# Finer interleaving of context quantisation with layer norm, query quantisation and x1 updates across ScalarE, VectorE and TensorE

A Trainium2 kernel in raw Bass, reviewed for correctness before it was run.

## The reference

~~~python
import numpy as np
import jax
import jax.numpy as jnp
def _softmax(x, axis=-1):
    return jax.nn.softmax(x, axis=axis)
def _gelu(x):
    return jax.nn.gelu(x, approximate=True)
def _silu(x):
    return jax.nn.silu(x)
def _sigmoid(x):
    return jax.nn.sigmoid(x)
def _layernorm(x, axis=-1, eps=1e-05):
    m = jnp.mean(x, axis=axis, keepdims=True)
    v = jnp.var(x, axis=axis, keepdims=True)
    return (x - m) / jnp.sqrt(v + eps)
def _scatter_add(tgt, idx, src, axis=0):
    return tgt.at[idx].add(src)
def _segment_sum(src, seg, n):
    return jax.ops.segment_sum(src, seg, n)
kernel_name = 'mk_perceiver_d1_seqx_r2_a2e981'
def setup_inputs(seed: int=0):
    np.random.seed(seed)
    _w = jnp.asarray
    def _rec_inputs():
        import jax
        import jax.numpy as jnp
        _rk = jax.random.key(seed)
        x = -0.000125 + 0.9999 * jax.random.normal(jax.random.fold_in(_rk, 1), (2, 128, 2048), jnp.float32)
        _lenS = 128 - jax.random.randint(jax.random.fold_in(_rk, 7), (2,), 0, max(1, 128 // 4) + 1, jnp.int32)
        _lenS2 = 2048 - jax.random.randint(jax.random.fold_in(_rk, 8), (2,), 0, max(1, 2048 // 4) + 1, jnp.int32)
        _ctx_4096P = jax.random.normal(jax.random.fold_in(_rk, 11), (2, 16, 2048), jnp.float32)
        _ctx_4096c = jax.random.dirichlet(jax.random.fold_in(_rk, 511), 0.3 * jnp.ones((16,), jnp.float32), (2, 2048))
        _ctx_4096t = jnp.einsum('bsk,bkd->bsd', _ctx_4096c, _ctx_4096P)
        _ctx_4096t = _ctx_4096t * jax.lax.rsqrt(jnp.mean(jnp.square(_ctx_4096t)) + 1e-12) * 0.953939
        ctx_4096 = -5.72187e-05 + 0.999849 * (_ctx_4096t + 0.3 * jax.random.normal(jax.random.fold_in(_rk, 611), (2, 2048, 2048), jnp.float32))
        return (x, ctx_4096)
    x, ctx_4096 = _rec_inputs()
    def _L0_xattn_setup():
        import jax, jax.numpy as jnp
        import numpy as np
        QMIN = 0.0
        QMAX = 255.0
        def fake_quant(x, scale, zp):
            s = scale.reshape(())
            z = zp.reshape(())
            q = jnp.clip(jnp.round(x / s + z), QMIN, QMAX)
            return (q - z) * s
        key = jax.random.key(seed)
        k1, k2 = jax.random.split(key)
        B, M, K, N = (4, 1024, 2048, 2048)
        x1 = jax.random.normal(k1, (B, M, K), dtype=jnp.float32)
        x2 = jax.random.normal(k2, (B, K, N), dtype=jnp.float32)
        x1_scale = jnp.full((1,), 8.0 / 255.0, dtype=jnp.float32)
        x1_zp = jnp.full((1,), 128.0, dtype=jnp.float32)
        x2_scale = jnp.full((1,), 8.0 / 255.0, dtype=jnp.float32)
        x2_zp = jnp.full((1,), 128.0, dtype=jnp.float32)
        return {'x1': x1, 'x2': x2, 'x1_scale': x1_scale, 'x1_zp': x1_zp, 'x2_scale': x2_scale, 'x2_zp': x2_zp}
    _L0_xattn_all = _L0_xattn_setup()
    _L0_xattn_in = {k: v for k, v in _L0_xattn_all.items() if k in ('x1_scale', 'x1_zp', 'x2_scale', 'x2_zp')}
    del _L0_xattn_all
    def _L0_attn_setup():
        import jax, jax.numpy as jnp
        import numpy as np
        HEADS = 32
        key = jax.random.key(seed)
        ks = jax.random.split(key, 5)
        H = 2048
        B, S = (2, 1024)
        w_scale = 1.0 / np.sqrt(H)
        return {'x': jax.random.normal(ks[0], (B, S, H), dtype=jnp.float32), 'attn_qkvw': jax.random.normal(ks[1], (H, 3 * H), dtype=jnp.float32) * w_scale, 'attn_qkvb': jax.random.normal(ks[2], (3 * H,), dtype=jnp.float32) * 0.02, 'attn_ow': jax.random.normal(ks[3], (H, H), dtype=jnp.float32) * w_scale, 'attn_ob': jax.random.normal(ks[4], (H,), dtype=jnp.float32) * 0.02}
    _L0_attn_all = _L0_attn_setup()
    _L0_attn_in = {k: v for k, v in _L0_attn_all.items() if k in ('attn_qkvw', 'attn_qkvb', 'attn_ow', 'attn_ob')}
    del _L0_attn_all
    def _L0_ffn_setup():
        import jax, jax.numpy as jnp
        import numpy as np
        R = 16
        NUM_EXPERTS = 8
        TOP_K = 2
        LORA_ALPHA = 32
        SCALING = LORA_ALPHA / R
        key = jax.random.key(seed)
        ks = jax.random.split(key, 6)
        d_in, d_out = (2048, 2048)
        x = jax.random.normal(ks[0], (4, 1024, d_in), dtype=jnp.float32)
        W_base = jax.random.normal(ks[1], (d_out, d_in), dtype=jnp.float32) * 0.02
        b_base = jax.random.normal(ks[2], (d_out,), dtype=jnp.float32) * 0.02
        W_router = jax.random.normal(ks[3], (NUM_EXPERTS, d_in), dtype=jnp.float32) * 0.01
        A = jax.random.normal(ks[4], (NUM_EXPERTS, R, d_in), dtype=jnp.float32) * 0.02
        B = jax.random.normal(ks[5], (NUM_EXPERTS, d_out, R), dtype=jnp.float32) * 0.02
        return {'x': x, 'W_base': W_base, 'b_base': b_base, 'W_router': W_router, 'A': A, 'B': B}
    _L0_ffn_all = _L0_ffn_setup()
    _L0_ffn_in = {k: v for k, v in _L0_ffn_all.items() if k in ('W_base', 'b_base', 'W_router', 'A', 'B')}
    del _L0_ffn_all
    return {'x': x, 'ctx_4096': ctx_4096, 'L0_xattn_x1_scale': _L0_xattn_in['x1_scale'], 'L0_xattn_x1_zp': _L0_xattn_in['x1_zp'], 'L0_xattn_x2_scale': _L0_xattn_in['x2_scale'], 'L0_xattn_x2_zp': _L0_xattn_in['x2_zp'], 'L0_attn_attn_qkvw': _L0_attn_in['attn_qkvw'], 'L0_attn_attn_qkvb': _L0_attn_in['attn_qkvb'], 'L0_attn_attn_ow': _L0_attn_in['attn_ow'], 'L0_attn_attn_ob': _L0_attn_in['attn_ob'], 'L0_ffn_W_base': _L0_ffn_in['W_base'], 'L0_ffn_b_base': _L0_ffn_in['b_base'], 'L0_ffn_W_router': _L0_ffn_in['W_router'], 'L0_ffn_A': _L0_ffn_in['A'], 'L0_ffn_B': _L0_ffn_in['B']}
def reference(x, ctx_4096, L0_xattn_x1_scale, L0_xattn_x1_zp, L0_xattn_x2_scale, L0_xattn_x2_zp, L0_attn_attn_qkvw, L0_attn_attn_qkvb, L0_attn_attn_ow, L0_attn_attn_ob, L0_ffn_W_base, L0_ffn_b_base, L0_ffn_W_router, L0_ffn_A, L0_ffn_B):
    import jax
    import jax.numpy as jnp
    def _L0_xattn_ref(x1, x2, x1_scale, x1_zp, x2_scale, x2_zp):
        import jax, jax.numpy as jnp
        import numpy as np
        QMIN = 0.0
        QMAX = 255.0
        def fake_quant(x, scale, zp):
            s = scale.reshape(())
            z = zp.reshape(())
            q = jnp.clip(jnp.round(x / s + z), QMIN, QMAX)
            return (q - z) * s
        q1 = fake_quant(x1, x1_scale, x1_zp)
        q2 = fake_quant(x2, x2_scale, x2_zp)
        return jnp.matmul(q1, q2)
    def _L0_attn_ref(x, attn_qkvw, attn_qkvb, attn_ow, attn_ob):
        import jax, jax.numpy as jnp
        import numpy as np
        HEADS = 32
        B, S, H = x.shape
        hd = H // HEADS
        scale = 1.0 / np.sqrt(hd)
        qkv = x @ attn_qkvw + attn_qkvb
        qkv = qkv.reshape(B, S, 3, HEADS, hd)
        q = jnp.transpose(qkv[:, :, 0], (0, 2, 1, 3))
        k = jnp.transpose(qkv[:, :, 1], (0, 2, 1, 3))
        v = jnp.transpose(qkv[:, :, 2], (0, 2, 1, 3))
        scores = jnp.einsum('bhqd,bhkd->bhqk', q, k) * scale
        probs = jax.nn.softmax(scores, axis=-1)
        ctx = jnp.einsum('bhqk,bhkd->bhqd', probs, v)
        ctx = jnp.transpose(ctx, (0, 2, 1, 3)).reshape(B, S, H)
        return ctx @ attn_ow + attn_ob
    def _L0_ffn_ref(x, W_base, b_base, W_router, A, B):
        import jax, jax.numpy as jnp
        import numpy as np
        R = 16
        NUM_EXPERTS = 8
        TOP_K = 2
        LORA_ALPHA = 32
        SCALING = LORA_ALPHA / R
        orig_shape = x.shape
        d_in = x.shape[-1]
        x_flat = x.reshape(-1, d_in)
        logits = x_flat @ W_router.T
        probs = jax.nn.softmax(logits, axis=-1)
        topk_probs, topk_idx = jax.lax.top_k(probs, TOP_K)
        topk_probs = topk_probs / jnp.sum(topk_probs, axis=-1, keepdims=True)
        onehot = jax.nn.one_hot(topk_idx, NUM_EXPERTS, dtype=x.dtype)
        combine = jnp.einsum('nk,nke->ne', topk_probs, onehot)
        h = jnp.einsum('nd,erd->ner', x_flat, A)
        hw = h * combine[:, :, None]
        expert_out = jnp.einsum('ner,eor->no', hw, B) * SCALING
        base_out = x_flat @ W_base.T + b_base
        out = base_out + expert_out
        return out.reshape(*orig_shape[:-1], W_base.shape[0])
    x = x + _L0_xattn_ref(_layernorm(x, axis=-1), ctx_4096, L0_xattn_x1_scale, L0_xattn_x1_zp, L0_xattn_x2_scale, L0_xattn_x2_zp)
    x = x + _L0_attn_ref(_layernorm(x, axis=-1), L0_attn_attn_qkvw, L0_attn_attn_qkvb, L0_attn_attn_ow, L0_attn_attn_ob)
    x = x + _L0_ffn_ref(_layernorm(x, axis=-1), L0_ffn_W_base, L0_ffn_b_base, L0_ffn_W_router, L0_ffn_A, L0_ffn_B)
    return x
_drawn_inputs = setup_inputs
def setup_inputs(seed=0):
    import zlib
    import numpy as np
    out = dict(_drawn_inputs(seed))
    spreads = {}
    factors = {'L0_attn_attn_qkvw': 8.0,
     'L0_attn_attn_qkvb': 8.0,
     'L0_attn_attn_ow': 8.0,
     'L0_attn_attn_ob': 195.606,
     'L0_ffn_b_base': 200.0,
     'L0_ffn_W_router': 8.0,
     'L0_ffn_A': 8.0,
     'L0_ffn_B': 8.0,
     'L0_ffn_W_base': 4.671}
    for name, (base, spread) in spreads.items():
        noise = np.random.default_rng([zlib.crc32(name.encode()), seed]).standard_normal(out[name].shape)
        drawn = base * np.exp(spread * noise) if base else spread * noise
        out[name] = jnp.asarray(drawn.astype(out[name].dtype))
    for name, factor in factors.items():
        out[name] = (out[name] * factor).astype(out[name].dtype)
    return out
~~~

## The kernel before

This version passed the check below.

Parts that the change does not touch are left out, as marked.

~~~python
import concourse.bass as bass
from concourse import mybir
from contextlib import ExitStack
B, T, D = 2, 128, 2048
P = 128
HEADS, HD = 32, 64
EXPERTS, RANK = 8, 16
LORA_SCALING = 32.0 / RANK
EPS = 1e-5
KT = D // P
COLS = 512
CH = D // COLS
PIECES = 4
KP = KT // PIECES
PIECE = KP * COLS
GROUPS = 4
TILES = 4
AW = EXPERTS * RANK + EXPERTS
SCALE = HD ** -0.5
ROUND = 1.5 * 2.0 ** 23
QMAX, QMID = 255.0, 128.0
CTX_PIECES = B * CH * PIECES
CTX_SLOTS = 2 * PIECES
OW0, BASE0, LORA = 12, 16, 17
WEIGHT_CHUNKS = 21
def perceiver_layer(nc, x_in, ctx_pieces, quant_in, qkv_pieces, qk_bias_in, v_bias_in, ow_pieces, ob_in,
                    base_pieces, base_bias_in, aw_pieces, expert_b_in, out):
    fp32, f32r, bf16, u32 = mybir.dt.float32, mybir.dt.float32r, mybir.dt.bfloat16, mybir.dt.uint32
    ALU = mybir.AluOpType
    ACT = mybir.ActivationFunctionType
    AX = mybir.AxisListType
    ctx = ExitStack()
    with ctx:
        def sb(name, shape, dt=fp32):
            return ctx.enter_context(nc.sbuf_tensor(name, shape, dt))
        def sem(name):
            return ctx.enter_context(nc.semaphore(name))
# ... lines 38 to 43 left out
        with nc.sbuf_tensor("ctx_raw", [P, CTX_SLOTS, PIECE], fp32) as ctx_raw:
# ... lines 45 to 52 left out
        xq = group[:, 2, :].bitcast(bf16)
        soft = sb("soft", [P, 4, COLS])
        probs = soft[:, 0:2, :]
        probsT = soft[:, 2:4, :]
# ... lines 57 to 61 left out
        rows = sb("rows", [P, 2, D])
        ctx_q = rows[:, :, :].rearrange("p a n -> p (a n)").bitcast(bf16).rearrange(
            "p (s n) -> p s n", s=PIECES)
        expert_b = rows[:, 1, :]
        col_term = sb("col_term", [P, COLS])
        ident = sb("ident", [P, P])
        ident_bf = sb("ident_bf", [P, P], bf16)
# ... lines 69 to 74 left out
        row_sum = sb("row_sum", [P, B])
        stats = sb("stats", [P, B, CH, 6])
        mean_var = sb("mean_var", [P, B, 2])
        var_eps, root, inv_root, better, rstd, xq_scale, xq_bias = (sb(n, [P, B]) for n in (
# ... lines 79 to 85 left out
        top_idf = sb("top_idf", [P, B, EXPERTS])
        route_max, route_sum, route_inv, top2_sum, top2_inv = (sb(n, [P, B]) for n in (
            "route_max", "route_sum", "route_inv", "top2_sum", "top2_inv"))
        top2_weight = sb("top2_weight", [P, B, 2])
        ps = ctx.enter_context(nc.psum_tensor("ps", [P, 8, COLS], fp32))
        SET_A, SET_B = 0, 2
        SCORES, PROBST, ATT = 4, 6, 7
        x_in_done = [sem(f"x_in_done{b}") for b in range(B)]
        quant_in_done = sem("quant_in_done")
        qk_bias_done = sem("qk_bias_done")
        ctx_in = [sem(f"ctx_in{s}") for s in range(CTX_SLOTS)]
        weights_in = [sem(f"weights_in{j}") for j in range(PIECES)]
        row_in = [sem(f"row_in{i}") for i in range(2)]
        constants = sem("constants")
        ident_zero = sem("ident_zero")
        setup = sem("setup")
        quant_ready = sem("quant_ready")
        root_arg, root_done = sem("root_arg"), sem("root_done")
        xq_affine = sem("xq_affine")
        xq_scaled = sem("xq_scaled")
        xq_ready = sem("xq_ready")
        xq_summed = sem("xq_summed")
        xq_turned = sem("xq_turned")
        xqT_ready = sem("xqT_ready")
        ctx_scaled = sem("ctx_scaled")
        ctx_rounded = sem("ctx_rounded")
        ctx_quantised = sem("ctx_quantised")
        ctx_used = sem("ctx_used")
        col_ready = sem("col_ready")
        col_added = sem("col_added")
        x1_ready = sem("x1_ready")
        x1_stats = sem("x1_stats")
        normalised = sem("normalised")
        xn_turned = sem("xn_turned")
        xT_hi_ready = sem("xT_hi_ready")
        xT_ready = sem("xT_ready")
        w_hi_ready = sem("w_hi_ready")
        w_ready = sem("w_ready")
        w_used = sem("w_used")
        m0_done = sem("m0_done")
        qk_stored = sem("qk_stored")
        v_stored = sem("v_stored")
        scored = sem("scored")
        max_ready, neg_max_ready = sem("max_ready"), sem("neg_max_ready")
        exp_ready = sem("exp_ready")
        inv_sum_ready = sem("inv_sum_ready")
        probs_ready = sem("probs_ready")
        probs_turned = sem("probs_turned")
        probsT_ready = sem("probsT_ready")
        att_done = sem("att_done")
        att_hi_ready = sem("att_hi_ready")
        att_ready = sem("att_ready")
        bias_added = sem("bias_added")
        x2_ready = sem("x2_ready")
        x2_stats = sem("x2_stats")
        h_part_ready = sem("h_part_ready")
        h_ready = sem("h_ready")
        route_exps = sem("route_exps")
        route_arg = sem("route_arg")
# ... lines 145 to 151 left out
        block = ctx.enter_context(nc.Block())
        def ctx_slot(c, j):
            return c % 2 * PIECES + j
        def ctx_bank(n):
            return SET_A if n % 2 else SET_B
        def columns(n):
            return bass.ds(n * COLS, COLS)
        @block.sync
        def _(sp):
            sp.dma_start(quant[:, :], quant_in.partition_broadcast(P)).then_inc(quant_in_done, 16)
            sp.dma_start(x[:, 0, :], x_in[0, :, :]).then_inc(x_in_done[0], 16)
            def ctx_piece(c, slot):
                sp.dma_start(ctx_raw[:, slot, :], ctx_pieces[c, slot % PIECES, :, :]).then_inc(ctx_in[slot], 16)
            for slot in range(PIECES):
                ctx_piece(0, slot)
            sp.dma_start(x[:, 1, :], x_in[1, :, :]).then_inc(x_in_done[1], 16)
            for slot in range(PIECES, CTX_SLOTS):
                ctx_piece(1, slot)
            sp.dma_start(qk_bias[:, :], qk_bias_in).then_inc(qk_bias_done, 16)
            with sp.Fori(1, B * CH // 2) as pair:
                for slot in range(CTX_SLOTS):
                    sp.wait_ge(ctx_rounded, (pair - 1) * CTX_SLOTS + slot + 1)
                    ctx_piece(2 * pair + slot // PIECES, slot)
            def weight_piece(source, c, w, j):
# ... lines 176 to 193 left out
            for c in range(CH):
                for b in range(B):
                    sp.wait_ge(out_ready, 2 * c + b + 1)
                    sp.dma_start(out[b, :, c * COLS:(c + 1) * COLS], x[:, b, c * COLS:(c + 1) * COLS])\
                      .then_inc(stored, 16)
            sp.wait_ge(stored, 16 * CH * B)
        @block.gpsimd
        def _(pool):
# ... lines 202 to 211 left out
            for b in range(B):
                for n in range(CH):
                    pool.wait_ge(col_ready, b * CH + n + 1)
                    pool.tensor_tensor(col_term[:, :], col_term[:, :], x[:, b, columns(n)], ALU.add)\
                        .then_inc(col_added, 1)
            pool.wait_ge(ctx_used, CTX_PIECES)
            pool.dma_start(rows[:, 0, :], v_bias_in.partition_broadcast(P)).then_inc(row_in[0], 16)
            pool.dma_start(rows[:, 1, :], ob_in.partition_broadcast(P)).then_inc(row_in[1], 16)
# ... lines 220 to 232 left out
        def _(act):
            def ln_root(k, b):
                act.wait_ge(root_arg, k)
                act.activation(root[:, b:b + 1], var_eps[:, b:b + 1], ACT.Sqrt).then_inc(root_done, 1)
            def xq_scale_shift(b):
                act.wait_ge(xq_affine, b + 1)
                if b:
                    act.wait_ge(xq_summed, b)
                act.activation(xn, x[:, b, :], ACT.Identity, scale=xq_scale[:, b:b + 1],
                               bias=xq_bias[:, b:b + 1]).then_inc(xq_scaled, 1)
            def xq_sums(b):
                act.wait_ge(xq_ready, b + 1)
                act.activation(xn, xq, ACT.Copy, accum_out=row_sum[:, b:b + 1]).then_inc(xq_summed, 1)
            def xq_copies(b):
                for i in range(2):
                    act.wait_ge(xq_turned, 2 * b + i + 1)
                    act.activation(xqT[:, b, 8 * i:8 * i + 8, :].rearrange("p k t -> p (k t)"),
                                   ps[:, 4 + 2 * b + i, :].bitcast(bf16), ACT.Copy).then_inc(xqT_ready, 1)
            def ctx_scale(c, j):
                part = ctx_raw[:, ctx_slot(c, j), :]
                act.wait_ge(ctx_in[ctx_slot(c, j)], 16 * (c // 2 + 1))
                act.activation(part, part, ACT.Identity, scale=inv_s2[:, 0:1],
                               bias=quant[:, 3:4]).then_inc(ctx_scaled, 1)
            def ctx_columns(b, n):
                c = b * CH + n
                act.wait_ge(ctx_used, PIECES * (c + 1))
                if not (b == 0 and isinstance(n, int) and n == 0):
                    act.wait_ge(x1_ready, c)
                act.activation(col_term[:, :], ps[:, ctx_bank(n) + 1, :], ACT.Identity, scale=col_scale[:, 0:1],
                               bias=row_term[:, b:b + 1]).then_inc(col_ready, 1)
            def xT_round(k, b):
                for i in range(4):
                    act.wait_ge(xn_turned, k + i + 1)
                    act.activation(xT_hi[:, 4 * i:4 * i + 4, b * T:(b + 1) * T],
                                   ps[:, 4 + i, :].rearrange("p (k t) -> p k t", k=4), ACT.Copy)\
                       .then_inc(xT_hi_ready, 1)
            def ctx_scales(c):
                for j in range(PIECES):
                    ctx_scale(c, j)
            ln_root(1, 0)
            xq_scale_shift(0)
            ctx_scale(0, 0)
            ctx_scale(0, 1)
            xq_copies(0)
            ctx_scale(0, 2)
            ctx_scale(0, 3)
            xq_sums(0)
            ctx_scale(1, 0)
            ctx_scale(1, 1)
            ln_root(2, 1)
            ctx_scale(1, 2)
            ctx_scale(1, 3)
            xq_scale_shift(1)
            act.wait_ge(quant_ready, 2)
            ctx_columns(0, 0)
            ctx_scale(2, 0)
            ctx_scale(2, 1)
            xq_sums(1)
            ctx_scale(2, 2)
            ctx_scale(2, 3)
            ctx_columns(0, 1)
            xq_copies(1)
            ctx_scales(3)
            ctx_columns(0, 2)
            ctx_scales(4)
            ctx_columns(0, 3)
            ctx_scales(5)
            ln_root(3, 0)
            act.wait_ge(quant_ready, 3)
            ctx_columns(1, 0)
            ctx_scales(6)
            xT_round(0, 0)
            ctx_columns(1, 1)
            ctx_scales(7)
            def split(w, j, used=None, width=PIECE):
                act.wait_ge(weights_in[j], 16 * (w + 1))
                if used is not None:
                    act.wait_ge(w_used, used)
                if width == PIECE:
                    dst, src = w_hi[:, j, :], raw[:, j, :]
                else:
                    dst = w_hi[:, j, 0:2 * width].rearrange("p (k c) -> p k c", k=KP)[:, :, 0:AW]
                    src = raw[:, j, 0:width].rearrange("p (k c) -> p k c", k=KP)
                act.activation(dst, src, ACT.Copy).then_inc(w_hi_ready, 1)
            def split_next(w, j):
                split(w + 1, j, PIECES * w + j + 1)
            def store_qk(which, g, w, guard=None):
                act.wait_ge(w_used, PIECES * (w + 1))
                if guard is not None:
                    act.wait_ge(*guard)
                dst, first = (qT, SET_A) if which == 0 else (kT, SET_B)
                for t in range(TILES):
                    ins = act.activation(dst[:, t, :], ps[:, first + t // 2, 256 * (t % 2):256 * (t % 2) + 256],
                                         ACT.Identity, bias=qk_bias[:, bass.ds(which * KT + g * TILES + t, 1)])
                ins.then_inc(qk_stored, 1)
            def exps(g, q):
                act.wait_ge(neg_max_ready, 4 * g + q + 1)
                if q >= 2:
                    act.wait_ge(probs_turned, 4 * g + q - 1)
                for t in range(TILES):
                    ins = act.activation(probs[:, q % 2, t * T:(t + 1) * T],
                                         ps[:, SCORES + q % 2, t * T:(t + 1) * T], ACT.Exp, scale=SCALE,
                                         bias=neg_max[:, q, t:t + 1], accum_out=exp_sum[:, q, t:t + 1])
# ... lines 336 to 341 left out
            def att_round(g, b):
                act.wait_ge(att_done, 2 * g + b + 1)
                act.activation(attT_hi[:, bass.ds(g * TILES, TILES), b * T:(b + 1) * T],
                               ps[:, ATT, :].rearrange("p (t n) -> p t n", t=TILES), ACT.Copy)\
                   .then_inc(att_hi_ready, 1)
            act.wait_ge(ctx_rounded, CTX_PIECES - PIECES)
            split(0, 0)
            ctx_columns(1, CH - 2)
            split(0, 1)
            ctx_columns(1, CH - 1)
            split(0, 2)
            ln_root(4, 1)
            split(0, 3)
            xT_round(4, 1)
            act.wait_ge(qk_bias_done, 16)
            for j in range(PIECES):
# ... lines 358 to 401 left out
            split_next(OW0 + 3, 1)
            xT_round(8, 0)
            split_next(OW0 + 3, 2)
            split_next(OW0 + 3, 3)
            ln_root(6, 1)
            xT_round(12, 1)
            for j in range(PIECES):
                split(LORA, j, PIECES * BASE0 + j + 1, width=KP * AW)
# ... lines 410 to 424 left out
        def _(dve):
            steps = [0]
            def step(ins):
                steps[0] += 1
                ins.then_inc(setup, 1)
                dve.wait_ge(setup, steps[0])
            def ln_start(k, b):
                step(dve.bn_aggr(mean_var[:, b, :], stats[:, b, :, :].rearrange("p c s -> p (c s)")))
                dve.tensor_scalar(var_eps[:, b:b + 1], mean_var[:, b, 1:2], EPS, None, ALU.add)\
                   .then_inc(root_arg, 1)
            def ln_finish(k, b):
                dve.wait_ge(root_done, k)
                s = slice(b, b + 1)
                step(dve.reciprocal(inv_root[:, s], root[:, s]))
                step(dve.tensor_scalar(better[:, s], var_eps[:, s], inv_root[:, s], root[:, s], ALU.mult, ALU.add))
                step(dve.tensor_scalar(better[:, s], better[:, s], 0.5, None, ALU.mult))
                step(dve.reciprocal(rstd[:, s], better[:, s]))
            def normalise(b):
                dve.tensor_scalar(xn, x[:, b, :], mean_var[:, b, 0:1], rstd[:, b:b + 1], ALU.subtract, ALU.mult)\
                   .then_inc(normalised, 1)
            def quant_terms():
                dve.wait_ge(quant_in_done, 16)
                dve.reciprocal(inv_s1[:, :], quant[:, 0:1])
                dve.tensor_scalar(off1[:, :], quant[:, 1:2], -1.0, QMID, ALU.mult, ALU.add)
                dve.tensor_scalar(off2[:, :], quant[:, 3:4], -1.0, QMID, ALU.mult, ALU.add)
                step(dve.tensor_tensor(s12[:, :], quant[:, 0:1], quant[:, 2:3], ALU.mult))
                step(dve.tensor_tensor(off12[:, :], s12[:, :], off2[:, :], ALU.mult))
                dve.tensor_tensor(col_scale[:, :], s12[:, :], off1[:, :], ALU.mult)
                dve.reciprocal(inv_s2[:, :], quant[:, 2:3]).then_inc(quant_ready, 1)
            def to_integers(dst, a):
                return dve.tensor_scalar(dst, a, ROUND, ROUND + QMID, ALU.add, ALU.subtract)
            def cut(a):
                return dve.tensor_scalar(a, a, -QMID, QMAX - QMID, ALU.max, ALU.min)
            def ln1_start(b):
                dve.wait_ge(x_in_done[b], 16)
                for n in range(CH):
                    ins = dve.bn_stats(stats[:, b, n, :], x[:, b, n * COLS:(n + 1) * COLS])
                step(ins)
                ln_start(b + 1, b)
            def ln1_affine(b):
                ln_finish(b + 1, b)
                s = slice(b, b + 1)
                step(dve.tensor_scalar(xq_scale[:, s], rstd[:, s], inv_s1[:, 0:1], None, ALU.mult))
                step(dve.tensor_scalar(xq_bias[:, s], xq_scale[:, s], mean_var[:, b, 0:1], -1.0, ALU.mult, ALU.mult))
                dve.tensor_scalar(xq_bias[:, s], xq_bias[:, s], quant[:, 1:2], None, ALU.add).then_inc(xq_affine, 1)
            def ln1_quantise(b):
                dve.wait_ge(xq_scaled, b + 1)
                if b:
                    dve.wait_ge(xq_turned, 2)
                step(to_integers(xq, xn))
                cut(xq).then_inc(xq_ready, 1)
            quant_terms()
            ln1_start(0)
            ln1_affine(0)
            ln1_quantise(0)
            def ctx_round(c, j, first):
                dve.wait_ge(ctx_scaled, PIECES * c + j + 1)
                if not first:
                    dve.wait_ge(ctx_used, PIECES * (c - 1) + j + 1)
                to_integers(ctx_q[:, j, :], ctx_raw[:, ctx_slot(c, j), :]).then_inc(ctx_rounded, 1)
            def ctx_cut(c, j):
                dve.wait_ge(ctx_rounded, PIECES * c + j + 1)
                cut(ctx_q[:, j, :]).then_inc(ctx_quantised, 1)
            def ctx_pair(c, j, first=False):
                ctx_round(c, j, first)
                ctx_round(c, j + 1, first)
                ctx_cut(c, j)
                ctx_cut(c, j + 1)
            def x1_update(b, n):
                c = b * CH + n
                dve.wait_ge(col_added, c + 1)
                dve.scalar_tensor_tensor(out=x[:, b, columns(n)], in0=ps[:, ctx_bank(n), :], scalar=s12[:, 0:1],
                                         in1=col_term[:, :], op0=ALU.mult, op1=ALU.add).then_inc(x1_ready, 1)
                dve.wait_ge(x1_ready, c + 1)
                dve.bn_stats(stats[:, b, bass.ds(n, 1), :].rearrange("p a s -> p (a s)"), x[:, b, columns(n)])\
                   .then_inc(x1_stats, 1)
            def row_terms(b):
                dve.wait_ge(xq_summed, b + 1)
                step(dve.tensor_scalar(row_term[:, b:b + 1], off1[:, :], float(D), row_sum[:, b:b + 1],
                                       ALU.mult, ALU.add))
                dve.tensor_scalar(row_term[:, b:b + 1], row_term[:, b:b + 1], off12[:, 0:1], None,
                                  ALU.mult).then_inc(quant_ready, 1)
            def xT_rest(k, b):
                for i in range(4):
                    dve.wait_ge(xT_hi_ready, k + i + 1)
                    part = xT_hi[:, 4 * i:4 * i + 4, b * T:(b + 1) * T].bitcast(fp32)
                    dve.tensor_tensor(xT_lo[:, 4 * i:4 * i + 4, b * T:(b + 1) * T],
                                      ps[:, 4 + i, :].rearrange("p (k t) -> p k t", k=4), part,
                                      ALU.subtract).then_inc(xT_ready, 1)
            ctx_pair(0, 0, first=True)
            ctx_pair(0, 2, first=True)
            ln1_start(1)
            ctx_pair(1, 0)
            row_terms(0)
            ln1_affine(1)
            ctx_pair(1, 2)
            x1_update(0, 0)
            ln1_quantise(1)
            ctx_pair(2, 0)
            ctx_pair(2, 2)
            row_terms(1)
            x1_update(0, 1)
            ctx_pair(3, 0)
            ctx_pair(3, 2)
            x1_update(0, 2)
            ctx_pair(4, 0)
            ctx_pair(4, 2)
            x1_update(0, 3)
            dve.wait_ge(x1_stats, CH)
            ln_start(3, 0)
            ctx_pair(5, 0)
            ctx_pair(5, 2)
            ln_finish(3, 0)
            dve.wait_ge(xq_turned, 2 * B)
            normalise(0)
            x1_update(1, 0)
            ctx_pair(6, 0)
            ctx_pair(6, 2)
            xT_rest(0, 0)
            x1_update(1, 1)
            ctx_pair(7, 0)
            ctx_pair(7, 2)
            def split(w, j, width=PIECE):
                dve.wait_ge(w_hi_ready, PIECES * w + j + 1)
                if width == PIECE:
                    dst, src, hi = w_lo[:, j, :], raw[:, j, :], w_hi[:, j, :].bitcast(fp32)
                else:
                    both = w_hi[:, j, 0:2 * width].rearrange("p (k c) -> p k c", k=KP)
                    dst, hi = both[:, :, AW:2 * AW], both[:, :, 0:AW].bitcast(fp32)
                    src = raw[:, j, 0:width].rearrange("p (k c) -> p k c", k=KP)
                dve.tensor_tensor(dst, src, hi, ALU.subtract).then_inc(w_ready, 1)
            split(0, 0)
            x1_update(1, CH - 2)
            split(0, 1)
            x1_update(1, CH - 1)
            dve.wait_ge(x1_stats, 2 * CH)
            ln_start(4, 1)
            ln_finish(4, 1)
            dve.wait_ge(xn_turned, 4)
            normalise(1)
            split(0, 2)
            split(0, 3)
            xT_rest(4, 1)
            def store_v(g, w, bank):
                dve.wait_ge(w_used, PIECES * (w + 1))
                for b in range(B):
                    dve.tensor_tensor(v[:, b, :], ps[:, bank + b, :], rows[:, 0, columns(g)], ALU.add)\
                       .then_inc(v_stored, 1)
            dve.wait_ge(row_in[0], 16)
            for j in range(PIECES - 1):
                split(1, j)
# ... lines 576 to 628 left out
            def x2_update(w, c, b, bank, used=None):
                dve.wait_ge(w_used, PIECES * (w + 1) if used is None else used)
                xc = x[:, b, c * COLS:(c + 1) * COLS]
                dve.tensor_tensor(xc, xc, ps[:, bank, :], ALU.add).then_inc(x2_ready, 1)
                updates[0] += 1
                dve.wait_ge(x2_ready, updates[0])
                dve.bn_stats(stats[:, b, c, :], xc).then_inc(x2_stats, 1)
            attention_1(GROUPS - 1, OW0)
            att_rest(GROUPS - 1, 1)
# ... lines 638 to 658 left out
            split(BASE0, 1)
            xT_rest(8, 0)
            split(BASE0, 2)
            x2_update(OW0 + 3, 3, 1, SET_A + 1)
# ... lines 663 to 667 left out
            normalise(1)
            xT_rest(12, 1)
            for j in range(PIECES):
                split(LORA, j, width=KP * AW)
# ... lines 672 to 678 left out
            for b in range(B):
                step(dve.tensor_reduce(route_max[:, b:b + 1], h[:, b * AW + P:(b + 1) * AW], AX.X, ALU.max))
                dve.tensor_scalar(route_max[:, b:b + 1], route_max[:, b:b + 1], -1.0, None, ALU.mult)\
                   .then_inc(route_arg, 1)
            dve.wait_ge(constants, 4)
            for b in range(B):
                s = slice(b, b + 1)
                dve.wait_ge(route_exps, b + 1)
                step(dve.reciprocal(route_inv[:, s], route_sum[:, s]))
                step(dve.tensor_scalar(route_prob[:, b, :], route_exp[:, b, :], route_inv[:, s], None, ALU.mult))
                step(dve.max(top_prob[:, b, :], route_prob[:, b, :]))
                step(dve.max_index(top_id[:, b, :], top_prob[:, b, :], route_prob[:, b, :]))
                dve.tensor_copy(top_idf[:, b, :], top_id[:, b, :])
                step(dve.tensor_tensor(top2_sum[:, s], top_prob[:, b, 0:1], top_prob[:, b, 1:2], ALU.add))
                step(dve.reciprocal(top2_inv[:, s], top2_sum[:, s]))
                step(dve.tensor_scalar(top2_weight[:, b, :], top_prob[:, b, 0:2], top2_inv[:, s], LORA_SCALING,
                                       ALU.mult, ALU.mult))
                dve.tensor_scalar(one_hot[:, b, :], expert_ids[:, :], top_idf[:, b, 1:2], top2_weight[:, b, 1:2],
                                  ALU.is_equal, ALU.mult)
                step(dve.tensor_scalar(combine[:, b, :], expert_ids[:, :], top_idf[:, b, 0:1],
                                       top2_weight[:, b, 0:1], ALU.is_equal, ALU.mult))
                step(dve.tensor_tensor(combine[:, b, :], combine[:, b, :], one_hot[:, b, :], ALU.add))
                for e in range(EXPERTS):
                    part = h[:, b * AW + e * RANK:b * AW + (e + 1) * RANK]
# ... lines 703 to 709 left out
            def out_update(c, bank):
                dve.wait_ge(out_summed, c + 1)
                for b in range(B):
                    xc = x[:, b, c * COLS:(c + 1) * COLS]
                    dve.tensor_tensor(xc, xc, ps[:, bank + b, :], ALU.add).then_inc(out_ready, 1)
            dve.wait_ge(bias_added, 2 * B)
# ... lines 716 to 722 left out
        def _(pe):
            def ctx_chunk(b, n, bank0):
                c = b * CH + n
                for j in range(PIECES):
                    pe.wait_ge(ctx_quantised, PIECES * c + j + 1)
                    for k in range(KP):
                        kt = j * KP + k
                        moving = ctx_q[:, j, k * COLS:(k + 1) * COLS]
                        for lhsT, bank in ((xqT[:, b, kt, :], bank0), (ones_bf[:, :], bank0 + 1)):
                            ins = pe.matmul(ps[:, bass.ds(bank, 1), :].rearrange("p a n -> p (a n)"), lhsT, moving,
                                            start=kt == 0, stop=kt == KT - 1)
                    ins.then_inc(ctx_used, 1)
            def turn_xn(k, b):
                pe.wait_ge(normalised, k // 4 + 1)
                for i in range(4):
                    if k:
                        pe.wait_ge(xT_ready, k - 4 + i + 1)
                    for t in range(4):
                        kt = 4 * i + t
                        ins = pe.transpose(ps[:, 4 + i, t * P:(t + 1) * P], xn[:, kt * P:(kt + 1) * P], ident[:, :])
                    ins.then_inc(xn_turned, 1)
            def turn_xq(b):
                pe.wait_ge(xq_ready, b + 1)
                for i in range(2):
                    for t in range(8):
                        kt = 8 * i + t
                        ins = pe.transpose(ps[:, 4 + 2 * b + i, :].bitcast(bf16)[:, t * P:(t + 1) * P],
                                           xq[:, kt * P:(kt + 1) * P], ident_bf[:, :])
                    ins.then_inc(xq_turned, 1)
            pe.wait_ge(constants, 4)
            turn_xq(0)
            pe.wait_ge(xqT_ready, 2)
            with pe.Fori(0, 2) as n:
                ctx_chunk(0, n, 2 - 2 * n)
            turn_xq(1)
            with pe.Fori(2, CH) as n:
                pe.wait_ge(x1_ready, n - 1)
                ctx_chunk(0, n, 6 - 2 * n)
            pe.wait_ge(xqT_ready, 4)
            with pe.Fori(0, 2) as n:
                pe.wait_ge(x1_ready, n + CH - 1)
                ctx_chunk(1, n, 2 - 2 * n)
            turn_xn(0, 0)
            with pe.Fori(2, CH) as n:
                pe.wait_ge(x1_ready, n + CH - 1)
                ctx_chunk(1, n, 6 - 2 * n)
            def tokens_piece(lhs_hi, lhs_lo, j, first_bank, batches, closes=True):
                for b in batches:
                    tok = slice(b * T, (b + 1) * T)
                    for k in range(KP):
                        kt = j * KP + k
                        cols = slice(k * COLS, (k + 1) * COLS)
                        for n, (a, w) in enumerate(((lhs_hi, w_hi), (lhs_hi, w_lo), (lhs_lo, w_hi))):
                            ins = pe.matmul(ps[:, first_bank + b, :], a[:, kt, tok], w[:, j, cols],
                                            start=kt == 0 and n == 0,
                                            stop=closes and kt == KT - 1 and n == 2)
                return ins
            def piece_ready(w, j):
                pe.wait_ge(w_ready, PIECES * w + j + 1)
            def tokens_chunk(lhs_hi, lhs_lo, w, bank):
                for j in range(PIECES):
                    piece_ready(w, j)
                    tokens_piece(lhs_hi, lhs_lo, j, bank, range(B)).then_inc(w_used, 1)
            def features_product(j, k, t, bank):
                kt = j * KP + k
                cols = slice(k * COLS + t * P, k * COLS + (t + 1) * P)
                for n, (wp, a) in enumerate(((w_hi, xT_hi), (w_hi, xT_lo), (w_lo, xT_hi))):
                    ins = pe.matmul(ps[:, bank + t // 2, 256 * (t % 2):256 * (t % 2) + 256],
                                    wp[:, j, cols], a[:, kt, :], start=kt == 0 and n == 0 and t % 2 == 0,
                                    stop=kt == KT - 1 and n == 2, skip_group_check=True)
                return ins
            def features_piece(w, j, bank):
# ... lines 795 to 823 left out
            def scores(g, q):
# ... lines 825 to 827 left out
                for t in range(TILES):
                    ins = pe.matmul(ps[:, SCORES + q % 2, t * T:(t + 1) * T], qT[r, t, tok], kT[r, t, tok],
                                    start=True, stop=True)
                ins.then_inc(scored, 1)
            def turn_probs(g, q):
# ... lines 833 to 839 left out
            def attend(g, b):
# ... lines 841 to 844 left out
                for t in range(TILES):
                    for odd in range(2):
                        head = 2 * t + odd
                        ins = pe.matmul(ps[HD * odd:HD * (odd + 1), ATT, t * T:(t + 1) * T],
                                        v[:, b, head * HD:(head + 1) * HD], probsT[:, odd, t * T:(t + 1) * T],
                                        start=True, stop=True)
                ins.then_inc(att_done, 1)
            with pe.Fori(1, GROUPS) as g:
                wq = 3 * g
                last = g - 1
                pe.wait_ge(qk_stored, 2 * g)
                scores(last, 0)
                scores(last, 1)
                features_first(wq, SET_A, g)
                turn_probs(last, 0)
                scores(last, 2)
                features_piece(wq, 1, SET_A)
                turn_probs(last, 1)
                scores(last, 3)
                features_piece(wq, 2, SET_A)
                attend(last, 0)
                turn_probs(last, 2)
                features_piece(wq, 3, SET_A)
                turn_probs(last, 3)
                features_piece(wq + 1, 0, SET_B)
                attend(last, 1)
                for j in range(1, PIECES):
                    features_piece(wq + 1, j, SET_B)
                pe.wait_ge(qk_stored, 2 * g + 1)
                tokens_chunk(xT_hi, xT_lo, wq + 2, SET_A)
            def ow_piece(w, j, bank, batches=range(B)):
                piece_ready(w, j)
                return tokens_piece(attT_hi, attT_lo, j, bank, batches)
            last = GROUPS - 1
            pe.wait_ge(qk_stored, 2 * GROUPS)
            scores(last, 0)
            scores(last, 1)
            pe.wait_ge(att_ready, 2 * last)
            ow_piece(OW0, 0, SET_B).then_inc(w_used, 1)
            turn_probs(last, 0)
            scores(last, 2)
            ow_piece(OW0, 1, SET_B).then_inc(w_used, 1)
            turn_probs(last, 1)
            scores(last, 3)
            ow_piece(OW0, 2, SET_B).then_inc(w_used, 1)
            attend(last, 0)
            turn_probs(last, 2)
            ow_piece(OW0 + 1, 0, SET_A).then_inc(w_used, 1)
            turn_probs(last, 3)
            pe.wait_ge(att_ready, 2 * last + 1)
            ow_piece(OW0, 3, SET_B, (0,))
            attend(last, 1)
            ow_piece(OW0 + 1, 1, SET_A).then_inc(w_used, 1)
            pe.wait_ge(att_ready, 2 * last + 2)
            ow_piece(OW0, 3, SET_B, (1,)).then_inc(w_used, 1)
            ow_piece(OW0 + 1, 2, SET_A).then_inc(w_used, 1)
# ... lines 901 to 913 left out
            for j in range(PIECES):
                piece_ready(BASE0, j)
                tokens_piece(xT_hi, xT_lo, j, SET_B, (0,), closes=False)
                if j == 2:
                    turn_xn(12, 1)
            pe.wait_ge(xT_ready, 16)
            for j in range(PIECES):
                tokens_piece(xT_hi, xT_lo, j, SET_B, (1,), closes=False).then_inc(w_used, 1)
            for j in range(PIECES):
                piece_ready(LORA, j)
# ... lines 924 to 931 left out
            def base_chunk(c, bank):
                for j in range(PIECES):
                    piece_ready(LORA + c, j)
                    tokens_piece(xT_hi, xT_lo, j, bank, range(B), closes=False).then_inc(w_used, 1)
            def add_lora(c, bank):
                for b in range(B):
                    ins = pe.matmul(ps[:, bank + b, :], hwT[:, b, :], expert_b[:, c * COLS:(c + 1) * COLS],
                                    start=False, stop=True)
                ins.then_inc(out_summed, 1)
            pe.wait_ge(x2_ready, 8)
# ... lines 942 to 959 left out
def kernel(x, ctx_4096, L0_xattn_x1_scale, L0_xattn_x1_zp, L0_xattn_x2_scale, L0_xattn_x2_zp, L0_attn_attn_qkvw,
# ... lines 961 to 985 left out
    arrays = {name: np.ascontiguousarray(t) for name, t in arrays.items()}
    nc = bacc.Bacc("TRN2", target_bir_lowering=False, num_devices=1, dynamic_dma_scratch_size=4096)
    args = [nc.dram_tensor(n, t.shape, mybir.dt.from_np(t.dtype), kind="ExternalInput").ap()
            for n, t in arrays.items()]
    out = nc.dram_tensor("out", (B, T, D), mybir.dt.float32, kind="ExternalOutput").ap()
# ... lines 991 to 994 left out
~~~

## The change

The change reschedules the first phase, which quantises the context, at the grain of single pieces. ScalarE scales runs of pieces through `ctx_scales(first, last)`. VectorE rounds piece p and then clips piece p-1, so the wait between a round and its own clip is hidden behind other work. Layer-norm statistics, row terms, x1 updates and the transposed-activation split are placed between pieces, and the second batch's query transposes move behind the first batch's context chunks so that TensorE is not held up by them.

~~~diff
--- before.py
+++ after.py
@@ -111,8 +111,9 @@
         ctx_rounded = sem("ctx_rounded")
         ctx_quantised = sem("ctx_quantised")
         ctx_used = sem("ctx_used")
         col_ready = sem("col_ready")
+        x0_stats = sem("x0_stats")
         col_added = sem("col_added")
         x1_ready = sem("x1_ready")
         x1_stats = sem("x1_stats")
         normalised = sem("normalised")
@@ -259,52 +260,49 @@
                 if not (b == 0 and isinstance(n, int) and n == 0):
                     act.wait_ge(x1_ready, c)
                 act.activation(col_term[:, :], ps[:, ctx_bank(n) + 1, :], ACT.Identity, scale=col_scale[:, 0:1],
                                bias=row_term[:, b:b + 1]).then_inc(col_ready, 1)
-            def xT_round(k, b):
-                for i in range(4):
+            def xT_round(k, b, tiles=range(4)):
+                for i in tiles:
                     act.wait_ge(xn_turned, k + i + 1)
                     act.activation(xT_hi[:, 4 * i:4 * i + 4, b * T:(b + 1) * T],
                                    ps[:, 4 + i, :].rearrange("p (k t) -> p k t", k=4), ACT.Copy)\
                        .then_inc(xT_hi_ready, 1)
-            def ctx_scales(c):
-                for j in range(PIECES):
-                    ctx_scale(c, j)
+            act.wait_ge(quant_ready, 1)
+            def ctx_scales(first, last):
+                for p in range(first, last + 1):
+                    ctx_scale(p // PIECES, p % PIECES)
             ln_root(1, 0)
             xq_scale_shift(0)
-            ctx_scale(0, 0)
-            ctx_scale(0, 1)
+            ctx_scales(0, 1)
             xq_copies(0)
-            ctx_scale(0, 2)
-            ctx_scale(0, 3)
+            ctx_scales(2, 3)
             xq_sums(0)
-            ctx_scale(1, 0)
-            ctx_scale(1, 1)
+            ctx_scales(4, 7)
             ln_root(2, 1)
-            ctx_scale(1, 2)
-            ctx_scale(1, 3)
-            xq_scale_shift(1)
             act.wait_ge(quant_ready, 2)
             ctx_columns(0, 0)
-            ctx_scale(2, 0)
-            ctx_scale(2, 1)
+            ctx_scales(8, 8)
+            xq_scale_shift(1)
+            ctx_scales(9, 11)
+            ctx_columns(0, 1)
             xq_sums(1)
-            ctx_scale(2, 2)
-            ctx_scale(2, 3)
-            ctx_columns(0, 1)
+            ctx_scales(12, 15)
+            ctx_columns(0, 2)
             xq_copies(1)
-            ctx_scales(3)
-            ctx_columns(0, 2)
-            ctx_scales(4)
+            ctx_scales(16, 19)
             ctx_columns(0, 3)
-            ctx_scales(5)
+            ctx_scales(20, 22)
             ln_root(3, 0)
             act.wait_ge(quant_ready, 3)
+            ctx_scales(23, 23)
             ctx_columns(1, 0)
-            ctx_scales(6)
-            xT_round(0, 0)
+            ctx_scales(24, 26)
+            xT_round(0, 0, range(0, 2))
+            ctx_scales(27, 27)
+            xT_round(0, 0, range(2, 4))
             ctx_columns(1, 1)
-            ctx_scales(7)
+            ctx_scales(28, 31)
             def split(w, j, used=None, width=PIECE):
                 act.wait_ge(weights_in[j], 16 * (w + 1))
                 if used is not None:
                     act.wait_ge(w_used, used)
@@ -454,13 +452,12 @@
             def to_integers(dst, a):
                 return dve.tensor_scalar(dst, a, ROUND, ROUND + QMID, ALU.add, ALU.subtract)
             def cut(a):
                 return dve.tensor_scalar(a, a, -QMID, QMAX - QMID, ALU.max, ALU.min)
+            def ln1_stats(b, n):
+                dve.bn_stats(stats[:, b, n, :], x[:, b, n * COLS:(n + 1) * COLS]).then_inc(x0_stats, 1)
             def ln1_start(b):
-                dve.wait_ge(x_in_done[b], 16)
-                for n in range(CH):
-                    ins = dve.bn_stats(stats[:, b, n, :], x[:, b, n * COLS:(n + 1) * COLS])
-                step(ins)
+                dve.wait_ge(x0_stats, CH * (b + 1))
                 ln_start(b + 1, b)
             def ln1_affine(b):
                 ln_finish(b + 1, b)
                 s = slice(b, b + 1)
@@ -473,24 +470,25 @@
                     dve.wait_ge(xq_turned, 2)
                 step(to_integers(xq, xn))
                 cut(xq).then_inc(xq_ready, 1)
             quant_terms()
+            dve.wait_ge(x_in_done[0], 16)
+            for n in range(CH):
+                ln1_stats(0, n)
             ln1_start(0)
             ln1_affine(0)
             ln1_quantise(0)
-            def ctx_round(c, j, first):
-                dve.wait_ge(ctx_scaled, PIECES * c + j + 1)
-                if not first:
-                    dve.wait_ge(ctx_used, PIECES * (c - 1) + j + 1)
-                to_integers(ctx_q[:, j, :], ctx_raw[:, ctx_slot(c, j), :]).then_inc(ctx_rounded, 1)
-            def ctx_cut(c, j):
-                dve.wait_ge(ctx_rounded, PIECES * c + j + 1)
-                cut(ctx_q[:, j, :]).then_inc(ctx_quantised, 1)
-            def ctx_pair(c, j, first=False):
-                ctx_round(c, j, first)
-                ctx_round(c, j + 1, first)
-                ctx_cut(c, j)
-                ctx_cut(c, j + 1)
+            def ctx_cut(p):
+                dve.wait_ge(ctx_rounded, p + 1)
+                cut(ctx_q[:, p % PIECES, :]).then_inc(ctx_quantised, 1)
+            def ctx_quantise(first, last):
+                for p in range(first, last + 1):
+                    dve.wait_ge(ctx_scaled, p + 1)
+                    if p >= PIECES:
+                        dve.wait_ge(ctx_used, p - PIECES + 1)
+                    to_integers(ctx_q[:, p % PIECES, :], ctx_raw[:, p % CTX_SLOTS, :]).then_inc(ctx_rounded, 1)
+                    if p:
+                        ctx_cut(p - 1)
             def x1_update(b, n):
                 c = b * CH + n
                 dve.wait_ge(col_added, c + 1)
                 dve.scalar_tensor_tensor(out=x[:, b, columns(n)], in0=ps[:, ctx_bank(n), :], scalar=s12[:, 0:1],
@@ -503,48 +501,55 @@
                 step(dve.tensor_scalar(row_term[:, b:b + 1], off1[:, :], float(D), row_sum[:, b:b + 1],
                                        ALU.mult, ALU.add))
                 dve.tensor_scalar(row_term[:, b:b + 1], row_term[:, b:b + 1], off12[:, 0:1], None,
                                   ALU.mult).then_inc(quant_ready, 1)
-            def xT_rest(k, b):
-                for i in range(4):
+            def xT_rest(k, b, tiles=range(4)):
+                for i in tiles:
                     dve.wait_ge(xT_hi_ready, k + i + 1)
                     part = xT_hi[:, 4 * i:4 * i + 4, b * T:(b + 1) * T].bitcast(fp32)
                     dve.tensor_tensor(xT_lo[:, 4 * i:4 * i + 4, b * T:(b + 1) * T],
                                       ps[:, 4 + i, :].rearrange("p (k t) -> p k t", k=4), part,
                                       ALU.subtract).then_inc(xT_ready, 1)
-            ctx_pair(0, 0, first=True)
-            ctx_pair(0, 2, first=True)
+            ctx_quantise(0, 3)
+            dve.wait_ge(x_in_done[1], 16)
+            ln1_stats(1, 0)
+            ln1_stats(1, 1)
+            ctx_quantise(4, 4)
+            ln1_stats(1, 2)
+            ln1_stats(1, 3)
+            row_terms(0)
+            ctx_quantise(5, 5)
             ln1_start(1)
-            ctx_pair(1, 0)
-            row_terms(0)
+            ctx_quantise(6, 6)
             ln1_affine(1)
-            ctx_pair(1, 2)
+            ctx_quantise(7, 8)
             x1_update(0, 0)
+            ctx_quantise(9, 9)
             ln1_quantise(1)
-            ctx_pair(2, 0)
-            ctx_pair(2, 2)
+            ctx_quantise(10, 12)
+            x1_update(0, 1)
             row_terms(1)
-            x1_update(0, 1)
-            ctx_pair(3, 0)
-            ctx_pair(3, 2)
+            ctx_quantise(13, 16)
             x1_update(0, 2)
-            ctx_pair(4, 0)
-            ctx_pair(4, 2)
+            ctx_quantise(17, 20)
             x1_update(0, 3)
             dve.wait_ge(x1_stats, CH)
             ln_start(3, 0)
-            ctx_pair(5, 0)
-            ctx_pair(5, 2)
+            ctx_quantise(21, 22)
             ln_finish(3, 0)
             dve.wait_ge(xq_turned, 2 * B)
+            ctx_quantise(23, 23)
             normalise(0)
+            ctx_quantise(24, 24)
             x1_update(1, 0)
-            ctx_pair(6, 0)
-            ctx_pair(6, 2)
-            xT_rest(0, 0)
+            ctx_quantise(25, 26)
+            xT_rest(0, 0, range(0, 2))
+            ctx_quantise(27, 27)
+            xT_rest(0, 0, range(2, 4))
+            ctx_quantise(28, 28)
             x1_update(1, 1)
-            ctx_pair(7, 0)
-            ctx_pair(7, 2)
+            ctx_quantise(29, 31)
+            ctx_cut(31)
             def split(w, j, width=PIECE):
                 dve.wait_ge(w_hi_ready, PIECES * w + j + 1)
                 if width == PIECE:
                     dst, src, hi = w_lo[:, j, :], raw[:, j, :], w_hi[:, j, :].bitcast(fp32)
@@ -753,12 +758,12 @@
             turn_xq(0)
             pe.wait_ge(xqT_ready, 2)
             with pe.Fori(0, 2) as n:
                 ctx_chunk(0, n, 2 - 2 * n)
-            turn_xq(1)
             with pe.Fori(2, CH) as n:
                 pe.wait_ge(x1_ready, n - 1)
                 ctx_chunk(0, n, 6 - 2 * n)
+            turn_xq(1)
             pe.wait_ge(xqT_ready, 4)
             with pe.Fori(0, 2) as n:
                 pe.wait_ge(x1_ready, n + CH - 1)
                 ctx_chunk(1, n, 2 - 2 * n)
~~~

## The check

The check is the build for the chip, then a run in the instruction-level simulator with its race detector on. The run must end, and the outputs must be finite and agree with the reference within bounds. The ways it can end:

A. it passes
B. a data race: two accesses to the same memory (SBUF, PSUM or DRAM) that nothing orders, a PSUM bank conflict among them
C. a semaphore race: a wait that different increments can meet, or an increment or clear that is not ordered with a wait and can change what the wait sees
D. deadlock or hang: instructions wait on each other for ever, whether the build finds the cycle, the simulator stops, or the run times out
E. NaN or inf turns up in an output or on the way
F. wrong values: finite, but they differ from the reference by more than the check allows
G. a read of memory that was never written or still holds another tile's data, or an access out of bounds
H. the build refuses the kernel: no space, an operand or instruction that the hardware rules do not allow, or a check of the builder such as low-precision accumulation
I. the chip stops the program with an error

## The review, before the run

The main risk is progress. Each engine runs in order, all three queues were re-ordered, and the clip of a piece now comes after the wait for the next piece.

**Lag in `ctx_quantise`.** For each p, VectorE runs `dve.wait_ge(ctx_scaled, p + 1)`, then the `ctx_used` wait, the round, and only then `ctx_cut(p - 1)`. So `ctx_quantised` reaches 4(c+1) only after piece 4(c+1) of the next chunk has been scaled. Anything ScalarE does before scaling piece 4(c+1) must therefore not depend on chunk c being finished.

Boundary by boundary:
- Piece 4: ScalarE first needs `xq_copies(0)` and `xq_sums(0)`, which depend only on `xq_ready` 1 and `turn_xq(0)`. Safe.
- Piece 8: it follows `ctx_columns(0, 0)`, which needs `ctx_used` 4. `ctx_cut(3)` ran at p=4. Safe.
- Piece 12: it follows `ctx_columns(0, 1)`, which needs `ctx_used` 8 and `x1_ready` 1. `ctx_cut(7)` ran at p=8 and `x1_update(0, 0)` precedes p=9. `xq_sums(1)` needs `xq_ready` 2, given before p=10. Safe.
- Piece 16: it follows `ctx_columns(0, 2)` (`ctx_used` 12, `x1_ready` 2, both met) and then `xq_copies(1)`, which waits for `xq_turned` 3.

**Piece 16 in detail.** `xq_turned` 3 comes from `turn_xq(1)`. The change moves that call behind `pe.Fori(2, CH)`. The n=3 trip of that loop runs `ctx_chunk(0, 3, 0)`, whose last piece waits for `ctx_quantised` >= 4*3+3+1 = 16.

The sixteenth increment is `ctx_cut(15)`. VectorE issues it inside `ctx_quantise(13, 16)` at p=16, after `dve.wait_ge(ctx_scaled, 17)`. The seventeenth `ctx_scaled` is ScalarE's `ctx_scales(16, 19)`, which stands after `xq_copies(1)`.

The three engines then wait as follows:
- PE: `ctx_quantised` >= 16, value 15.
- VectorE: `ctx_scaled` >= 17, value 16.
- ScalarE: `xq_turned` >= 3, value 2.

No other instruction increments any of these. GpSimd waits for `col_ready` 4 and the DMA queue for `ctx_rounded` 17, so neither can break the cycle. The old order was free of it twice over: `turn_xq(1)` preceded chunk 2, and `ctx_pair` clipped both of its pieces before going on.

**Checked and safe up to that point:**
- `ctx_raw` slots: reloads wait for `ctx_rounded`, and ScalarE waits for `ctx_in` at 16*(c//2+1).
- `ctx_q`: rewriting slot p%4 waits for `ctx_used` >= p-3, and the in-place clip waits for `ctx_rounded` >= p.
- `x0_stats`: 4 per batch against `CH * (b + 1)`; VectorE is the only incrementer.
- `inv_s2` and `quant`: the added `act.wait_ge(quant_ready, 1)` covers ScalarE's reads.
- `xn` and `xq`: the second `xq_scale_shift` waits for `xq_summed` 1. The second quantise waits for `xq_turned` 2, and VectorE has already waited for `xq_summed` 1 in `row_terms(0)`.
- `col_term`: it is rewritten after `x1_ready` and read by GpSimd after `col_ready`.
- PSUM: chunks alternate banks 2/3 and 0/1 behind `x1_ready`; `turn_xq(0)` uses 4 and 5, `turn_xq(1)` 6 and 7.
- The arithmetic, shapes and dtypes are unchanged.
- Later boundaries (pieces 20, 24, 28) show no similar cycle, since `xn_turned` 1 to 4 need only `normalised` 1 and chunks through c=5, and `ctx_cut(23)` comes at p=24.

Least trusted place: the moved `turn_xq(1)` together with `xq_copies(1)` ahead of `ctx_scales(16, 19)`.

Chances: A 2%, B 1%, C 1%, D 94%, E 0.5%, F 0.5%, G 0.3%, H 0.5%, I 0.2%.

Forecast: D

## The result

The version deadlocked.

~~~text
DeadlockException: Deadlock detected!
simulate(): machine quiescent with 32 timeline(s) still parked — deadlock:
  core 0 I-1083: parked on SemWait { wait: SyncWait { sync_type: semaphore, id: 130, ant_name: Some("ctx_scaled"), wait_mode: sem_ge_imm, wait_value: Some(17), wait_reg: None }, receive_overhead_ns: 11 }
  core 0 I-1866: parked on DeviceAcquire { device: Engine { engine: PE, component: WAIT_STAGE }, role: OTHER, parts: DeviceParts { mask: 65535, mode: 0 } }
  core 0 I-1866: parked on SemWait { wait: SyncWait { sync_type: semaphore, id: 132, ant_name: Some("ctx_quantised"), wait_mode: sem_ge_reg, wait_value: None, wait_reg: Some("PE_tmp_1863") }, receive_overhead_ns: 29 }
  core 0 I-1867: parked on DeviceAcquire { device: Engine { engine: PE, component: WAIT_STAGE }, role: OTHER, parts: DeviceParts { mask: 65535, mode: 0 } }
  core 0 I-1868: parked on DeviceAcquire { device: Engine { engine: PE, component: WAIT_STAGE }, role: OTHER, parts: DeviceParts { mask: 65535, mode: 0 } }
  core 0 I-1869: parked on DeviceAcquire { device: Engine { engine: PE, component: WAIT_STAGE }, role: OTHER, parts: DeviceParts { mask: 65535, mode: 0 } }
  core 0 I-1870: parked on DeviceAcquire { device: Engine { engine: PE, component: WAIT_STAGE }, role: OTHER, parts: DeviceParts { mask: 65535, mode: 0 } }
  core 0 I-1871: parked on DeviceAcquire { device: Engine { engine: PE, component: WAIT_STAGE }, role: OTHER, parts: DeviceParts { mask: 65535, mode: 0 } }
  core 0 I-1872: parked on DeviceAcquire { device: Engine { engine: PE, component: WAIT_STAGE }, role: OTHER, parts: DeviceParts { mask: 65535, mode: 0 } }
  core 0 I-1873: parked on DeviceAcquire { device: Engine { engine: PE, component: WAIT_STAGE }, role: OTHER, parts: DeviceParts { mask: 65535, mode: 0 } }
  core 0 I-336: parked on SemWait { wait: SyncWait { sync_type: semaphore, id: 134, ant_name: Some("col_ready"), wait_mode: sem_ge_imm, wait_value: Some(4), wait_reg: None }, receive_overhead_ns: 35 }
  core 0 I-338: parked on DeviceAcquire { device: Engine { engine: Pool, component: WAIT_STAGE }, role: OTHER, parts: DeviceParts { mask: 65535, mode: 0 } }
  core 0 I-340: parked on DeviceAcquire { device: Engine { engine: Pool, component: WAIT_STAGE }, role: OTHER, parts: DeviceParts { mask: 65535, mode: 0 } }
  core 0 I-342: parked on DeviceAcquire { device: Engine { engine: Pool, component: WAIT_STAGE }, role: OTHER, parts: DeviceParts { mask: 65535, mode: 0 } }
  core 0 I-344: parked on DeviceAcquire { device: Engine { engine: Pool, component: WAIT_STAGE }, role: OTHER, parts: DeviceParts { mask: 65535, mode: 0 } }
[cut]
~~~

## The repair

A later version passed the same check. Against the failing version:

~~~diff
--- before.py
+++ after.py
@@ -261,41 +261,42 @@
                     act.wait_ge(x1_ready, c)
                 act.activation(col_term[:, :], ps[:, ctx_bank(n) + 1, :], ACT.Identity, scale=col_scale[:, 0:1],
                                bias=row_term[:, b:b + 1]).then_inc(col_ready, 1)
             def xT_round(k, b, tiles=range(4)):
                 for i in tiles:
                     act.wait_ge(xn_turned, k + i + 1)
                     act.activation(xT_hi[:, 4 * i:4 * i + 4, b * T:(b + 1) * T],
                                    ps[:, 4 + i, :].rearrange("p (k t) -> p k t", k=4), ACT.Copy)\
                        .then_inc(xT_hi_ready, 1)
-            act.wait_ge(quant_ready, 1)
             def ctx_scales(first, last):
                 for p in range(first, last + 1):
                     ctx_scale(p // PIECES, p % PIECES)
+            act.wait_ge(quant_ready, 1)
             ln_root(1, 0)
             xq_scale_shift(0)
             ctx_scales(0, 1)
             xq_copies(0)
             ctx_scales(2, 3)
             xq_sums(0)
             ctx_scales(4, 7)
             ln_root(2, 1)
             act.wait_ge(quant_ready, 2)
             ctx_columns(0, 0)
             ctx_scales(8, 8)
             xq_scale_shift(1)
             ctx_scales(9, 11)
             ctx_columns(0, 1)
             xq_sums(1)
             ctx_scales(12, 15)
             ctx_columns(0, 2)
+            ctx_scales(16, 17)
             xq_copies(1)
-            ctx_scales(16, 19)
+            ctx_scales(18, 19)
             ctx_columns(0, 3)
             ctx_scales(20, 22)
             ln_root(3, 0)
             act.wait_ge(quant_ready, 3)
             ctx_scales(23, 23)
             ctx_columns(1, 0)
             ctx_scales(24, 26)
             xT_round(0, 0, range(0, 2))
             ctx_scales(27, 27)
~~~

## Which parts matter

Each of these was run through the same check:

- only the part of the repair at lines 270 to 270 (from `act.wait_ge(quant_ready, 1)`) of the failing version: deadlocked, as before
- only the part of the repair at lines 274 to 274 (from `ln_root(1, 0)`) of the failing version: deadlocked, as before
- only the part of the repair at lines 291 to 292 (from `xq_copies(1)`) of the failing version: passed the check

## Why

The fault is a cycle of three semaphore waits across VectorE, ScalarE and TensorE. Two edits make it together: the clip of a piece moved behind the wait for the next piece, and `turn_xq(1)` moved behind the second of the first batch's two context loops.

**VectorE.** In `ctx_quantise(13, 16)` each trip runs `dve.wait_ge(ctx_scaled, p + 1)`, then the round, then `ctx_cut(p - 1)`. At p=15 it clips piece 14, so `ctx_quantised` is 15. At p=16 the wait for `ctx_scaled` >= 17 stands before `ctx_cut(15)`, which would give the sixteenth increment.

**ScalarE.** After `ctx_scales(12, 15)` the count of `ctx_scaled` is 16. Next come `ctx_columns(0, 2)`, then `xq_copies(1)`, then `ctx_scales(16, 19)`. The first wait of `xq_copies(1)` is `2 * b + i + 1` = 3 on `xq_turned`, and it stands before the scale of piece 16.

**TensorE.** `pe.Fori(2, CH)` now stands before `turn_xq(1)`. In the n=3 trip, c=3, and the piece j=3 waits for `ctx_quantised` >= 4*3+3+1 = 16. The increments of `xq_turned` to 3 and 4 stand after that.

So VectorE waits for ScalarE's scale of piece 16, ScalarE for TensorE's `turn_xq(1)`, and TensorE for VectorE's `ctx_cut(15)`. None can be reached.

The tool agrees. One line is parked on `ctx_scaled` at 17. One is parked on `ctx_quantised` with its value in a register, so the 16 comes from the code. The line on `col_ready` at 4 belongs to the GpSimd adds, at b=0, n=3. It shows that `ctx_columns(0, 2)`, which gives `col_ready` 3, had run. The ScalarE wait on `xq_turned` is not in the part of the message printed; it follows from the code order.

**The repair.** The lines that matter are the new `ctx_scales(16, 17)` before `xq_copies(1)`, with `ctx_scales(18, 19)` after it. Run alone, that part passed the check. With piece 16 scaled first, `ctx_scaled` reaches 17 and VectorE rounds piece 16 and clips piece 15. TensorE then ends chunk 3 and runs `turn_xq(1)`, and `xq_copies(1)` proceeds. This breaks the cycle itself; it hides nothing from the checker.

Moving `act.wait_ge(quant_ready, 1)` below the definition of `ctx_scales` has nothing to do with it: a function definition emits no instruction, so the emitted order is unchanged. Each half of that move alone deadlocked as before.

**Not settled.** By the count, piece 16 alone before `xq_copies(1)` would be enough, and piece 17 is not needed to break the cycle (not run). Putting `turn_xq(1)` back before `pe.Fori(2, CH)`, or clipping piece 15 before the wait for piece 16, should also break it (not run).

## On a chip

Yes, the fault would hang on a chip: the three waits are real semaphore waits in three engines' instruction streams, and each increment that would meet one of them stands behind another of them. The Trainium skill's "Debugging Trainium Hangs" names an unsatisfiable set of semaphore waits as a cause of hangs; an execute that outlives its timeout is reported as `NRT_TIMEOUT` or status 1204. No chip run is shown.

## The review in hindsight

The review found the fault and forecast the right letter. The deciding step was to state the rule the new lag imposes, "Anything ScalarE does before scaling piece 4(c+1) must therefore not depend on chunk c being finished", and then test it at each chunk boundary. At piece 16 it followed `xq_copies(1)` to the moved `turn_xq(1)`, and from there to `ctx_quantised` >= 16.

Its values agree with the tool where the tool prints them: `ctx_scaled` 17 and `col_ready` 4. The part runs bear out its least trusted place: the run that put two scales ahead of `xq_copies(1)` passed. Its claim that the later boundaries show no similar cycle is also borne out, since that version ran to the end. No real flaw shows.

## What to carry to other kernels

When a pipeline is changed so that stage two of item p runs only after the wait for item p+1, list everything the producer does before item p+1 and check that none of it needs item p finished. The last item of each chunk is a likely place for this, because a consumer may need the whole chunk before it goes on. When a block is moved behind a loop on one engine, count the semaphore values the loop's last trip needs and follow them through the other engines' code order.
